# A change to a kernel

A Trainium2 kernel in raw Bass. Each change is traced through the code before it is run; then its result is given, and at the end why.

## The inputs

From the reference program:

~~~python
kernel_name = 'mk_conv_attn_hybrid_d2_conv_nhwc256_r4_432037'
~~~

The reference program's inputs, by name, type and shape:

~~~text
x: float32 [4, 16, 16, 64]
L0_conv_offset_w: float32 [3, 3, 64, 27]
L0_conv_offset_b: float32 [1, 1, 1, 27]
L0_conv_dcn_weight: float32 [64, 64, 3, 3]
L1_attn_w_qkv: float32 [768, 64]
L1_attn_w_out: float32 [64, 256]
L1_attn_b_out: float32 [64]
L1_attn_w1: float32 [256, 64]
L1_attn_wv: float32 [256, 64]
L1_attn_w2: float32 [64, 256]
L1_attn_ln1_g: float32 [64]
L1_attn_ln1_b: float32 [64]
L1_attn_ln2_g: float32 [64]
L1_attn_ln2_b: float32 [64]
L1_ffn_U_i: float32 [64, 64]
L1_ffn_V_i: float32 [64, 64]
L1_ffn_b_i: float32 [64]
L1_ffn_U_f: float32 [64, 64]
L1_ffn_V_f: float32 [64, 64]
L1_ffn_b_f: float32 [64]
L1_ffn_U_c: float32 [64, 64]
L1_ffn_V_c: float32 [64, 64]
L1_ffn_b_c: float32 [64]
L1_ffn_U_o: float32 [64, 64]
L1_ffn_V_o: float32 [64, 64]
L1_ffn_b_o: float32 [64]
~~~

## The kernel

This version passes the check below. Parts that the changes do not touch are left out, as marked.

~~~python
from contextlib import ExitStack
import numpy as np
import concourse.bass as bass
from concourse import mybir
F32 = mybir.dt.float32
BF16 = mybir.dt.bfloat16
ALU = mybir.AluOpType
ACT = mybir.ActivationFunctionType
AX = mybir.AxisListType
P = 128
B, SIDE, C = 4, 16, 64
N = SIDE * SIDE
TAPS = 9
OFFS = 3 * TAPS
OFFS2 = 2 * OFFS
ZC = TAPS * C // 2
HALVES = N // P
NHEADS, HD = 8, 32
HG = NHEADS * HD // P
HPG = NHEADS // HG
DFF = 256
FT = DFF // P
TT = 32
NT = N // TT
STEPS = TT
HC = C // 2
RING = 2 * STEPS
HATS_AT = 3
FIRST = EXP_TABLE = -3
QUERIES = -2
BLOCKS = (-2, -1, 0, 2)
HEADS = (12, 20)
GELU_TABLE = 19
PROJECT = 20
PROJECTED = 21
WIDEN = 22
GELU = 23
NARROW = 25
NARROWED = 26
STATS = (22, 26, 28)
AGGR = (23, 26, 28)
CENTRED = (24, 27)
SCALED = (24, 28, 29)
CELL_INPUT = 30
CELL_READY = 31
LEAD = 32
OUT_LAG = 1
GN_EPS = LN_EPS = 1e-5
COLS_LOAD = 4608
COLS_GROUPS = 4096
COLS_LN = 5632
COLS_TURN = 256
COLS_TURNED = 2048
NS_STEP = 820
NS_FILL = 54
NS_TABLE = 900
MOST = 3 * 512
COLS_EARLY = 512
NS_SCORES, NS_TURN, NS_WEIGH, NS_QUERIES = 535, 274, 290, 480
NS_PROJECT, NS_WIDEN, NS_NARROW, NS_INPUT, NS_PRELOAD, NS_STATES = 430, 545, 420, 140, 600, 210
K_ID, K_PAIR = 0, P
K_BASE = K_PAIR + P
K_GRID = K_BASE + HALVES * TAPS * 2
K_END = K_GRID + SIDE
CW_OW, CW_OB = 0, TAPS * OFFS2
CW_END = CW_OB + 1
AW_QKV, AW_OUT, AW_W1, AW_WV = 0, 768, 768 + HG * C, 768 + HG * C + DFF
AW_W2 = AW_WV + DFF
AW_BO = AW_W2 + FT * C
AW_END = AW_BO + 1
LW_V, LW_U, LW_END = 0, 3 * C, 6 * C
VEC_BO, VEC_G1, VEC_B1, VEC_G2, VEC_B2 = range(5)
def hybrid_kernel(nc, x_fm2, x_fm, conv_w, dcn_w, attn_w, lstm_w, vecs, consts, out):
    ctx = ExitStack()
    with ctx:
        def sb(name, shape, dt=F32):
            return ctx.enter_context(nc.sbuf_tensor(name, shape, dt))
        def bank(name):
            return ctx.enter_context(nc.psum_tensor(name, [P, 512], F32))
        def sem(name):
            return ctx.enter_context(nc.semaphore(name))
        X2 = sb("X2", [P, 2, N])
        X = sb("X", [C, B, N])
        CW = sb("CW", [P, CW_END])
        DW = sb("DW", [P, 2, TAPS * C])
        AW = sb("AW", [P, AW_END])
        LW = sb("LW", [C + 1, LW_END])
        VEC = sb("VEC", [P, 5, C])
        K = sb("K", [P, K_END])
# ... lines 90 to 93 left out
        OW = CW[:, CW_OW:CW_OB].rearrange("p (t o) -> p t o", t=TAPS)
        OB = CW[0:OFFS2, CW_OB:CW_OB + 1]
# ... lines 96 to 101 left out
        XN = sb("XN", [P, 2, SIDE + 2, SIDE + 2])
        XC = sb("XC", [P, 2, N])
        OM = sb("OM", [OFFS2, 2, N])
        POS = sb("POS", [P, 2, B, TAPS, HALVES])
        MK = sb("MK", [P, B, TAPS, HALVES])
        HAT = sb("HAT", [P, 2, B, TAPS, HALVES, SIDE])
        A = sb("A", [P, 4, HALVES, N])
        AT = sb("AT", [P, 4, 2, HALVES, P])
        Z = sb("Z", [P, 2, B, TAPS, C])
# ... lines 111 to 115 left out
        Y = sb("Y", [P, NT, C])
        YB = sb("YB", [P, NT, C])
        TB = sb("TB", [P, NT, C])
        YF = sb("YF", [P, B, N])
        KF = sb("KF", [P, HG, B, N])
        V = sb("V", [P, B, HALVES, NHEADS * HD])
        QB = sb("QB", [P, HG, B, HPG, TT])
        nmax = sb("nmax", [P, 2])
        rinv = sb("rinv", [P, 2])
        E = sb("E", [P, 2, N])
        ET = sb("ET", [P, 2, HALVES, P])
        O = sb("O", [P, HG, TT, B])
        AY = sb("AY", [P, P])
        R1 = sb("R1", [P, C])
        R2 = sb("R2", [P, C])
        X1 = sb("X1", [P, C])
        GE = sb("GE", [P, FT, P])
        FF = sb("FF", [P, FT, P])
        st = sb("st", [P, 3, 6])
        mv = sb("mv", [P, 3, 2])
        rs = sb("rs", [P, 3, 1])
        half_neg = sb("half_neg", [P, NT])
        T1 = sb("T1", [P, NT, C])
        LN3 = sb("LN3", [P, C])
        XT = sb("XT", [C + 1, NT, TT, B])
        VW = sb("VW", [P, 3, C])
        UW = sb("UW", [C + 1, 3, C])
        H = sb("H", [P, RING, B])
        SA = sb("SA", [C, 2, B, 3])
        TO = sb("TO", [C, B])
        OUT = sb("OUT", [P, 2, C])
        FB = sb("FB", [P, 512], BF16)
        banks = [bank(f"bank{i}") for i in range(8)]
        b_misc, b_om, b_omt = banks[0], banks[1], banks[2]
        b_z = banks[3:8] + banks[0:1]
        b_at = banks[1:4]
        b_cv = banks[4:6]
        b_t0 = (banks[0], banks[6])
        b_c0, b_c1, b_cs, b_s0, b_s1, b_et, b_pv, b_t = banks
        b_cell = [b_c0, b_c1]
        b_s = [b_s0, b_s1]
        b_v = [b_t, b_c0, b_c1, b_pv]
        rsum = [b_s[i][:, N:N + 1] for i in range(2)]
        CS = b_cs[C:P, 0:3 * B].rearrange("p (b q) -> p b q", q=3)
        TC = b_cs[C:P, 3 * B:4 * B]
        ld_x, ld_x1, ld_cw, ld_dw, ld_aw, ld_lw, ld_k, ld_v, zeroed, fb_zero, cs_zero = (sem(n) for n in (
            "ld_x", "ld_x1", "ld_cw", "ld_dw", "ld_aw", "ld_lw", "ld_k", "ld_v", "zeroed", "fb_zero", "cs_zero"))
        v_link = sem("v_link")
        p_link = sem("p_link")
        gn_sent, gn_avg, gn_var, gn_rs, xn_done, xc_done = (sem(n) for n in (
            "gn_sent", "gn_avg", "gn_var", "gn_rs", "xn_done", "xc_done"))
        om_mm, om_low, om_sb, omt_done, mask_act, dist, hat_abs, hat_act = (sem(n) for n in (
            "om_mm", "om_low", "om_sb", "omt_done", "mask_act", "dist", "hat_abs", "hat_act"))
        z_mm, z_sb, a_done, at_mm, at_sb, cv_mm, t0f_done = (sem(n) for n in (
# ... lines 170 to 175 left out
        yf_mm = sem("yf_mm")
        y_mm, r_done, ay_done, h_mm, ge_done, ff_done, ff_mm, t_mv, t_rs, t1_done, ln3_done, xt_mm, xt_done = (
            sem(n) for n in ("y_mm", "r_done", "ay_done", "h_mm", "ge_done", "ff_done", "ff_mm", "t_mv",
                             "t_rs", "t1_done", "ln3_done", "xt_mm", "xt_done"))
        centred, x1_done = sem("centred"), sem("x1_done")
        st_done = sem("st_done")
        tp_link = sem("tp_link")
        lw_done, ig_mm, o_mm, gates, o_gate, u_done, cell, tanh_c, h_done = (sem(n) for n in (
            "lw_done", "ig_mm", "o_mm", "gates", "o_gate", "u_done", "cell", "tanh_c", "h_done"))
        out_mm, out_add, stored = (sem(n) for n in ("out_mm", "out_add", "stored"))
        block = ctx.enter_context(nc.Block())
        GROUPS = [(b, k) for b in range(B) for k in range(TAPS)]
        UNITS = [(hg, b) for hg in range(HG) for b in range(B)]
        NU = len(UNITS)
        LAST = NT * STEPS
        def start(m):
            return m * STEPS - LEAD
        def at(g):
            return [(m, g - start(m)) for m in range(NT) if FIRST <= g - start(m) < LEAD]
        def leaving(g):
            m, o = divmod(g - OUT_LAG, STEPS)
            return m - 1 if o == 0 and 1 <= m <= NT else None
        VALUES_AT = (QUERIES, QUERIES + 1, 0, 1)
        VALUES_OUT_AT = (QUERIES, QUERIES + 1, 2, 3)
        SCORES_AT = [2 * u for u in range(NU)]
        EXP_AT = [2 * u + 1 for u in range(NU)]
        SUM_AT = [2 * u + 2 for u in range(NU)]
        TURN_AT = [2 * u + 3 for u in range(NU)]
        TURNED_AT = [2 * u + 4 for u in range(NU)]
        WEIGH_AT = [2 * u + 5 for u in range(NU)]
        EVERY = range(start(0) + FIRST, LAST + OUT_LAG + 2)
        def gate_out(m, gate, rows, cols):
            half, place = ((0, 0), (0, P), (C, 0))[gate]
            return b_cell[m % 2][half + rows.start:half + rows.stop, place + cols.start:place + cols.stop]
        @block.sync
        def _(sp):
            sp.dma_start(X2[:], x_fm2).then_inc(ld_x, 16)
            sp.dma_start(CW[:], conv_w).then_inc(ld_cw, 16)
            sp.dma_start(DW[:], dcn_w).then_inc(ld_dw, 16)
            sp.dma_start(AW[:], attn_w).then_inc(ld_aw, 16)
            sp.dma_start(VEC[:], vecs.rearrange("(o v) c -> o v c", o=1).to_broadcast([P, 5, C])).then_inc(ld_v, 16)
            for m in range(NT):
                sp.wait_ge(out_add, m + 1)
                if m >= 1:
                    sp.wait_ge(stored, 16 * m)
                sp.dma_start(out[m], OUT[:, m % 2, :]).then_inc(stored, 16)
            sp.wait_ge(stored, NT * 16)
        @block.gpsimd
        def _(pool):
            def link(ins, n=[0]):
                n[0] += 1
                ins.then_inc(p_link, 1)
                pool.wait_ge(p_link, n[0])
            nc.gpsimd.memset(XN[:], 0.0).then_inc(zeroed, 1)
            nc.gpsimd.memset(half_neg[:], -0.5).then_inc(zeroed, 1)
            nc.gpsimd.memset(H[:], 0.0).then_inc(zeroed, 1)
            nc.gpsimd.memset(VW[:], 0.0).then_inc(zeroed, 1)
            nc.gpsimd.memset(XT[:], 1.0).then_inc(zeroed, 1)
            nc.gpsimd.memset(SA[:], 1.0).then_inc(zeroed, 1)
            nc.gpsimd.memset(YF[:], 0.0).then_inc(zeroed, 1)
            nc.gpsimd.memset(AY[:], 0.0).then_inc(zeroed, 1)
            nc.gpsimd.memset(QB[:], 0.0).then_inc(zeroed, 1)
            pool.wait_ge(zeroed, 9)
            nc.gpsimd.memset(SA[:, 0, :, 0], 0.0).then_inc(zeroed, 1)
            pool.wait_ge(gn_var, 1)
            link(nc.gpsimd.tensor_scalar(gvar[:], gvar[:], GN_EPS, None, ALU.add))
            nc.gpsimd.tensor_tensor(grs[:, :, 0], gvar[:, :, 0], half_neg[:, 0:2], ALU.pow).then_inc(gn_rs, 1)
            pool.wait_ge(ld_lw, 16)
            for g, s in ((0, 0.5), (1, 1.0), (2, 0.5)):
                nc.gpsimd.tensor_scalar(VW[0:C, g, :], LW[0:C, LW_V + C * g:LW_V + C * (g + 1)], 0.5 * s, None,
                                        ALU.mult).then_inc(lw_done, 1)
                nc.gpsimd.tensor_scalar(UW[:, g, :], LW[:, LW_U + C * g:LW_U + C * (g + 1)], s, None,
                                        ALU.mult).then_inc(lw_done, 1)
            for i in range(2):
                half = slice(4 * i, 4 * i + 4)
                pool.wait_ge(ln0_mv, 4 * (i + 1))
                link(nc.gpsimd.tensor_scalar(rs0[:, half, 0], mv0[:, half, 1], LN_EPS, None, ALU.add))
                nc.gpsimd.tensor_tensor(rs0[:, half, 0], rs0[:, half, 0], half_neg[:, half], ALU.pow).then_inc(ln0_rs, 1)
            pool.wait_ge(ld_v, 16)
            pool.wait_ge(t0_sb, 2)
            nc.gpsimd.tensor_tensor(TB[:], T0[:], VEC[:, VEC_B2:VEC_B2 + 1, :].to_broadcast([P, NT, C]),
                                    ALU.add).then_inc(yb_done, 1)
            pool.wait_ge(y_done, NT)
            nc.gpsimd.tensor_tensor(YB[:], Y[:], VEC[:, VEC_BO:VEC_BO + 1, :].to_broadcast([P, NT, C]),
                                    ALU.add).then_inc(yb_done, 1)
            def inverse_root(m, j):
                i = 3 * m + j + 1
                pool.wait_ge(t_mv, i)
                nc.gpsimd.tensor_scalar(rs[:, j, :], mv[:, j, 1:2], LN_EPS, None, ALU.add).then_inc(tp_link, 1)
                pool.wait_ge(tp_link, i)
                nc.gpsimd.tensor_tensor(rs[:, j, :], rs[:, j, :], half_neg[:, 0:1], ALU.pow).then_inc(t_rs, 1)
            def normalised(m, u):
                i = NU * m + u
                pool.wait_ge(e_inv, i + 1)
                nc.gpsimd.tensor_scalar(E[:, i % 2, :], E[:, i % 2, :], rinv[:, i % 2:i % 2 + 1], 1.0, ALU.mult, ALU.mult
                                        ).then_inc(e_norm, 1)
            for g in EVERY:
                for m, o in at(g):
                    if m > 0 and o in SUM_AT:
                        normalised(m, SUM_AT.index(o))
                    if o in AGGR:
                        inverse_root(m, AGGR.index(o))
        @block.tensor
        def _(pe):
            def fill(cols, idle):
                while cols >= 128:
                    n = min(cols, 512)
                    nc.tensor.matmul(idle[:, 0:n], FB[:, 0:P], FB[:, 0:n], start=True, stop=True)
                    cols -= n
# ... lines 285 to 288 left out
            nc.tensor.matmul(b_misc[:, 0:4], pair, gme[:].rearrange("p j s -> p (j s)"),
                             start=True, stop=True).then_inc(gn_avg, 1)
            fill(COLS_GROUPS, banks[7])
            pe.wait_ge(ld_cw, 16)
# ... lines 293 to 299 left out
            def z(i):
                b, pt = divmod(i, 2)
                if i >= 3:
                    pe.wait_ge(z_sb, 2 * (i - 2))
                for m in range(2):
                    nc.tensor.matmul(b_z[2 * (i % 3) + m][:, 0:ZC],
                                     XC[:, b // 2, P * pt:P * (pt + 1)], DW[:, b % 2, ZC * m:ZC * (m + 1)],
                                     start=True, stop=True).then_inc(z_mm, 1)
            pe.wait_ge(ld_dw, 16)
            pe.wait_ge(xc_done, 2)
# ... lines 310 to 319 left out
            def turn(g):
                pe.wait_ge(a_done, g + 1)
                if g == 0:
                    pe.wait_ge(dist, 1)
                if g >= 3:
                    pe.wait_ge(at_sb, g - 2)
                for pt in range(2):
                    for h in range(HALVES):
                        q = 2 * pt + h
                        mm = nc.tensor.transpose(b_at[g % 3][:, P * q:P * (q + 1)],
                                                 A[:, g % 4, h, P * pt:P * (pt + 1)], ident)
                mm.then_inc(at_mm, 1)
            def gather(g):
                b, k = GROUPS[g]
                pe.wait_ge(at_sb, g + 1)
                if g == 0:
                    pe.wait_ge(z_sb, 4 * B)
                if k == 0 and b >= 2:
                    pe.wait_ge(t0f_done, 2 * (b - 1))
                for pt in range(2):
                    mm = nc.tensor.matmul(b_cv[b % 2][C * pt:C * (pt + 1), 0:N], Z[:, pt, b, k, :],
                                          AT[:, g % 4, pt, :, :], start=(k == 0), stop=(k == TAPS - 1))
                mm.then_inc(cv_mm, 1)
# ... lines 343 to 353 left out
            fill(COLS_LN, banks[7])
            for i in range(2):
                for n in range(4 * i, 4 * i + 4):
                    pe.wait_ge(y_done, n + 1)
                    mm = nc.tensor.transpose(banks[1 + i][0:C, P * (n % 4):P * (n % 4 + 1)], Y[:, n, :], ident)
                    fill(COLS_TURN, banks[7])
                mm.then_inc(yt_mm, 1)
            fill(COLS_TURNED, banks[7])
            pe.wait_ge(ld_aw, 16)
            pe.wait_ge(zeroed, 10)
            pe.wait_ge(yf_done, 2)
            for i in range(4):
                hg, m = divmod(i, 2)
                nc.tensor.matmul(banks[3 + i][:], AW[:, AW_QKV + 256 + P * hg:AW_QKV + 256 + P * (hg + 1)],
                                 YF[:, 2 * m:2 * m + 2, :], start=True, stop=True).then_inc(k_mm, 1)
            def values(b):
                if b == 3:
                    pe.wait_ge(k_sb, 4)
                for h in range(HALVES):
                    mm = nc.tensor.matmul(b_v[b][:, 256 * h:256 * (h + 1)], YF[:, b, P * h:P * (h + 1)],
                                          AW[:, AW_QKV + 512:AW_QKV + 768], start=True, stop=True)
                mm.then_inc(v_mm, 1)
            def queries(m):
                if m >= 1:
                    pe.wait_ge(et_sb, NU * m)
                else:
                    pe.wait_ge(k_sb, 3)
                for hg in range(HG):
                    mm = nc.tensor.matmul(b_et[:, P * hg:P * (hg + 1)], AW[:, AW_QKV + P * hg:AW_QKV + P * (hg + 1)],
                                          YF[:, :, TT * m:TT * (m + 1)], start=True, stop=True)
                mm.then_inc(q_mm, 1)
            def scores(m, u):
                hg, b = UNITS[u]
                i = NU * m + u
                if b == 0:
                    pe.wait_ge(q_done, NU * m + HPG * (hg + 1))
                if i >= 2:
                    pe.wait_ge(e_inv, i - 1)
                else:
                    pe.wait_ge(k_sb, 4)
                nc.tensor.matmul(b_s[i % 2][:, 0:N], QB[:, hg, b, :, :].rearrange("p h t -> p (h t)"), KF[:, hg, b, :],
                                 start=True, stop=True).then_inc(s_mm, 1)
            def turn_probs(m, u):
                i = NU * m + u
                if u == 0:
                    pe.wait_ge(q_done, NU * (m + 1))
                elif i >= 1:
                    pe.wait_ge(et_sb, i)
                pe.wait_ge(e_norm, i + 1)
                for h in range(HALVES):
                    mm = nc.tensor.transpose(b_et[:, P * h:P * (h + 1)], E[:, i % 2, P * h:P * (h + 1)], ident)
                mm.then_inc(et_mm, 1)
# ... lines 406 to 423 left out
            def project_turned(m):
                pe.wait_ge(o_done, HG * (m + 1))
                if m >= 1:
                    pe.wait_ge(xt_done, m)
                if m >= 2:
                    pe.wait_ge(out_add, m - 1)
                for hg in range(HG):
                    mm = nc.tensor.matmul(b_t[0:C, 0:P], AW[:, AW_OUT + C * hg:AW_OUT + C * (hg + 1)],
                                          O[:, hg, :, :].rearrange("p t b -> p (t b)"), start=(hg == 0), stop=(hg == HG - 1))
                mm.then_inc(yf_mm, 1)
            def project(m):
                for hg in range(HG):
                    mm = nc.tensor.matmul(b_pv[:, 0:C], O[:, hg, :, :].rearrange("p t b -> p (t b)"),
                                          AW[:, AW_OUT + C * hg:AW_OUT + C * (hg + 1)], start=(hg == 0), stop=(hg == HG - 1))
                mm.then_inc(y_mm, 1)
            def widen(m, part):
                dst = (b_t, b_pv)[part]
                if part == 0:
                    pe.wait_ge(ay_done, m + 1)
                else:
                    pe.wait_ge(r_done, 2 * m + 1)
                for j in range(FT):
                    w = AW_W1 + P * (FT * part + j)
                    mm = nc.tensor.matmul(dst[:, P * j:P * (j + 1)], AW[:, w:w + P], AY[:], start=True, stop=True)
                mm.then_inc(h_mm, 1)
            def narrow(m):
                pe.wait_ge(ff_done, m + 1)
                for j in range(FT):
                    mm = nc.tensor.matmul(b_t[:, 0:C], FF[:, j, :], AW[:, AW_W2 + C * j:AW_W2 + C * (j + 1)],
                                          start=(j == 0), stop=(j == FT - 1))
                mm.then_inc(ff_mm, 1)
            def turn_input(m):
                pe.wait_ge(ln3_done, m + 1)
                nc.tensor.transpose(b_t[0:C, 0:P], LN3[:], ident).then_inc(xt_mm, 1)
            def turn_states(m):
                pe.wait_ge(h_done, STEPS * (m + 1))
                pe.wait_ge(xt_done, min(m + 2, NT))
                r = slice(STEPS * (m % 2), STEPS * (m % 2) + STEPS)
                nc.tensor.transpose(b_t[:, 0:C], H[0:C, r, :].rearrange("p s b -> p (s b)"), ident[0:C, 0:C]
                                    ).then_inc(out_mm, 1)
            def preload(m):
                pe.wait_ge(xt_done, m + 1)
                if m >= 2:
                    pe.wait_ge(gates, STEPS * (m - 1))
                    pe.wait_ge(o_gate, STEPS * (m - 1))
                else:
                    pe.wait_ge(v_sb, B)
                    pe.wait_ge(lw_done, 6)
                    pe.wait_ge(zeroed, 10)
                for gate in range(3):
                    nc.tensor.matmul(gate_out(m, gate, slice(0, C), slice(0, P)), UW[:, gate, :],
                                     XT[:, m, :, :].rearrange("p s b -> p (s b)"), start=(gate != 1), stop=True,
                                     skip_group_check=True)
            def switched(g):
                return any(o in (EXP_TABLE + 1, GELU_TABLE + 1) for _, o in at(g))
            def planned(g):
                ns = 0
                for m, o in at(g):
                    ns += NS_QUERIES * (o == QUERIES) + NS_SCORES * (o in SCORES_AT) + NS_WEIGH * (o in WEIGH_AT)
                    ns += NS_TURN * (o in TURN_AT) + NS_PROJECT * (o in (PROJECT, PROJECTED))
                    ns += NS_WIDEN * (o in (WIDEN, WIDEN + 1)) + NS_NARROW * (o == NARROW)
                    ns += NS_INPUT * (o == CELL_INPUT) + NS_PRELOAD * (o == CELL_READY)
                return ns + NS_STATES * (leaving(g) is not None) - NS_TABLE * switched(g)
            def beside(g):
                for m, o in at(g):
                    if o == CELL_INPUT:
                        turn_input(m)
                    if o == CELL_READY:
                        preload(m)
                    if o == QUERIES:
# ... lines 494 to 513 left out
                if leaving(g) is not None:
                    turn_states(leaving(g))
            def gate_sums(m, s, gate):
                for r in (slice(0, HC), slice(HC, C)):
                    mm = nc.tensor.matmul(gate_out(m, gate, r, slice(B * s, B * (s + 1))), VW[0:C, gate, r],
                                          H[0:C, (STEPS * m + s - 1) % RING, :], start=False, stop=True,
                                          skip_group_check=True)
                return mm
# ... lines 522 to 540 left out
        def _(act):
            act.dma_start(K[:], consts).then_inc(ld_k, 16)
            act.dma_start(X[:], x_fm).then_inc(ld_x1, 16)
            act.dma_start(LW[:], lstm_w).then_inc(ld_lw, 16)
            act.wait_ge(gn_rs, 1)
            act.wait_ge(xn_done, 2)
            for j in range(2):
                nc.scalar.copy(XC[:, j, :].rearrange("p (y x) -> p y x", y=SIDE), XN[:, j, 1:SIDE + 1, 1:SIDE + 1]
                               ).then_inc(xc_done, 1)
            def z_out(i):
                b, pt = divmod(i, 2)
                for m in range(2):
                    act.wait_ge(z_mm, 2 * i + m + 1)
                    nc.scalar.copy(Z[:, pt, b, :, :].rearrange("p k f -> p (k f)")[:, ZC * m:ZC * (m + 1)],
                                   b_z[2 * (i % 3) + m][:, 0:ZC]).then_inc(z_sb, 1)
            act.wait_ge(om_mm, 1)
            for j in range(2):
                nc.scalar.activation(OM[:, j, :], b_om[0:OFFS2, N * j:N * (j + 1)], ACT.Identity, bias=OB
                                     ).then_inc(om_low, 1)
            z_out(0)
            act.wait_ge(omt_done, 1)
            for i in range(4):
                j, h = divmod(i, 2)
                src = b_omt[:, OFFS2 * i:OFFS2 * (i + 1)].rearrange("p (b o) -> p b o", b=2)[:, :, 18:27]
                nc.scalar.activation(MK[:, 2 * j:2 * j + 2, :, h], src, ACT.Tanh, scale=0.5).then_inc(mask_act, 1)
            def hats_abs(b):
                v = HAT[:, :, b, :, :, :].rearrange("p d k h v -> p d (k h v)")
                act.wait_ge(dist, b + 1)
                nc.scalar.activation(v, v, ACT.Abs).then_inc(hat_abs, 1)
            def hats_relu(b):
                v = HAT[:, :, b, :, :, :].rearrange("p d k h v -> p d (k h v)")
                act.wait_ge(hat_abs, b + 1)
                nc.scalar.activation(v, v, ACT.Relu, bias=1.0, scale=-1.0).then_inc(hat_act, 1)
            z_out(1)
# ... lines 575 to 579 left out
            for g, (b, k) in enumerate(GROUPS):
                if k == HATS_AT and b + 1 < B:
                    hats_abs(b + 1)
                if k == HATS_AT + 2 and b + 1 < B:
                    hats_relu(b + 1)
                act.wait_ge(at_mm, g + 1)
                if g >= 4:
                    act.wait_ge(cv_mm, g - 3)
                nc.scalar.copy(AT[:, g % 4, :, :, :].rearrange("p a h q -> p (a h q)"), b_at[g % 3][:]
                               ).then_inc(at_sb, 1)
            act.wait_ge(zeroed, 10)
            act.wait_ge(t0_mm, 2)
            nc.scalar.copy(T0[:, 4:8, :].rearrange("p n c -> p (n c)"), b_t0[1][:, 0:4 * C]).then_inc(t0_sb, 1)
            act.wait_ge(ln0_st, 1)
            nc.scalar.copy(T0[:, 0:4, :].rearrange("p n c -> p (n c)"), b_t0[0][:, 0:4 * C]).then_inc(t0_sb, 1)
            for i in range(2):
                act.wait_ge(yt_mm, i + 1)
                nc.scalar.copy(YF[0:C, :, P * i:P * (i + 1)].rearrange("p b q -> p q b"),
                               banks[1 + i][0:C, :].rearrange("p (q b) -> p q b", b=B)).then_inc(yf_done, 1)
            for i in range(4):
                hg, m = divmod(i, 2)
                act.wait_ge(k_mm, i + 1)
                nc.scalar.copy(KF[:, hg, 2 * m:2 * m + 2, :].rearrange("p b q -> p (b q)"), banks[3 + i][:]
                               ).then_inc(k_sb, 1)
            def blocks(m, part):
                act.wait_ge(q_mm, m + 1)
                if m >= 1:
                    act.wait_ge(s_mm, NU * m)
                hg = part // 2
                for h in range(2 * (part % 2), 2 * (part % 2) + 2):
                    r = slice(HD * h, HD * (h + 1))
                    nc.scalar.mul(QB[r, hg, :, h, :], b_et[r, P * hg:P * (hg + 1)].rearrange("p (b t) -> p b t", b=B),
                                  HD ** -0.5).then_inc(q_done, 1)
            def exponents(m, u):
                i = NU * m + u
                act.wait_ge(s_max, i + 1)
                if i >= 2:
                    act.wait_ge(et_mm, i - 1)
                nc.scalar.activation(E[:, i % 2, :], b_s[i % 2][:, 0:N], ACT.Exp, bias=nmax[:, i % 2:i % 2 + 1],
                                     accum_out=rsum[i % 2]).then_inc(e_done, 1)
            def turned(m, u):
                i = NU * m + u
                act.wait_ge(et_mm, i + 1)
                if i >= 2:
                    act.wait_ge(pv_mm, i - 1)
                nc.scalar.copy(ET[:, i % 2, :, :].rearrange("p h q -> p (h q)"), b_et[:, 0:N]).then_inc(et_sb, 1)
            def gelu(m):
                act.wait_ge(h_mm, 2 * m + 1)
                nc.scalar.activation(GE[:].rearrange("p j q -> p (j q)"), b_t[:, 0:FT * P], ACT.Gelu).then_inc(ge_done, 1)
            act.wait_ge(zeroed, 10)
            for g in EVERY:
                if 0 <= g < LAST:
                    m, s = divmod(g, STEPS)
                    act.wait_ge(ig_mm, g + 1)
                    nc.scalar.activation(SA[:, 0, :, 1:3].rearrange("p b g -> p g b"),
                                         b_cell[m % 2][0:C, 0:2 * P].rearrange("p (g s b) -> p g s b", g=2, b=B)[:, :, s, :],
                                         ACT.Tanh).then_inc(gates, 1)
                    act.wait_ge(o_mm, g + 1)
                    nc.scalar.activation(TO[:], gate_out(m, 2, slice(0, C), slice(B * s, B * (s + 1))), ACT.Tanh
                                         ).then_inc(o_gate, 1)
                    act.wait_ge(cell, g + 1)
                    nc.scalar.activation(TC, CS[:, :, 2], ACT.Tanh, scale=0.5).then_inc(tanh_c, 1)
                for m, o in at(g):
                    if o == EXP_TABLE:
                        nc.scalar.preload_act_table(ACT.Exp)
                    if o in BLOCKS:
                        blocks(m, BLOCKS.index(o))
                    if m == 0 and o in VALUES_OUT_AT[2:]:
                        b = VALUES_OUT_AT.index(o)
                        act.wait_ge(v_mm, b + 1)
                        nc.scalar.copy(V[:, b, :, :].rearrange("p h d -> p (h d)"), b_v[b][:]).then_inc(v_sb, 1)
                    if o in EXP_AT:
# ... lines 652 to 659 left out
        def _(dve):
            def link(ins, n=[0]):
                n[0] += 1
                ins.then_inc(v_link, 1)
                dve.wait_ge(v_link, n[0])
# ... lines 665 to 670 left out
                ins = nc.vector.bn_aggr(gmv[:, j, :], gstat[:, j, :])
            link(ins)
            nc.vector.tensor_copy(gme[:, :, 0:1], gmv[:, :, 0:1]).then_inc(gn_sent, 1)
            link(nc.vector.tensor_tensor(gsq[:], gmv[:, :, 0:1], gmv[:, :, 0:1], ALU.mult))
            nc.vector.tensor_tensor(gme[:, :, 1:2], gsq[:], gmv[:, :, 1:2], ALU.add).then_inc(gn_sent, 1)
            dve.wait_ge(gn_avg, 1)
            link(nc.vector.tensor_copy(gmv[:].rearrange("p j s -> p (j s)"), b_misc[:, 0:4]))
            link(nc.vector.tensor_tensor(gsq[:], gmv[:, :, 0:1], gmv[:, :, 0:1], ALU.mult))
            nc.vector.tensor_tensor(gvar[:], gmv[:, :, 1:2], gsq[:], ALU.subtract).then_inc(gn_var, 1)
            dve.wait_ge(zeroed, 10)
            dve.wait_ge(gn_rs, 1)
            for j in range(2):
                nc.vector.tensor_scalar(XN[:, j, 1:SIDE + 1, 1:SIDE + 1],
                                        X2[:, j, :].rearrange("p (y x) -> p y x", y=SIDE),
                                        gmv[:, j, 0:1], grs[:, j, :], ALU.subtract, ALU.mult).then_inc(xn_done, 1)
            for j in range(2):
                dve.wait_ge(om_low, j + 1)
                nc.vector.tensor_tensor(OM[:, j, :], b_om[C:C + OFFS2, N * j:N * (j + 1)], OM[:, j, :], ALU.add
                                        ).then_inc(om_sb, 1)
            dve.wait_ge(ld_k, 16)
            dve.wait_ge(omt_done, 1)
            dve.wait_ge(mask_act, 4)
            for i in range(4):
# ... lines 694 to 696 left out
                for bb in range(2):
                    ins = nc.vector.tensor_tensor(POS[:, :, 2 * j + bb, :, h].rearrange("p d k -> p k d"),
                                                  src[:, bb], base[:, h], ALU.add)
            link(ins)
            pos = POS[:].rearrange("p d b k h -> p (d b k h)")
            nc.vector.tensor_scalar(MK[:], MK[:], 0.5, 0.5, ALU.mult, ALU.add)
            link(nc.vector.tensor_scalar(pos, pos, 0.0, float(SIDE + 1), ALU.max, ALU.min))
            def distances(b):
                kh = TAPS * HALVES
                p_b = POS[:, :, b, :, :].rearrange("p d k h -> p d (k h)")
                nc.vector.tensor_tensor(HAT[:, :, b, :, :, :].rearrange("p d k h v -> p d (k h) v"),
                                        p_b[:, :, :, None].to_broadcast([P, 2, kh, SIDE]),
                                        grid[:, None, None, :].to_broadcast([P, 2, kh, SIDE]),
                                        ALU.subtract).then_inc(dist, 1)
            def masked(b):
                dve.wait_ge(hat_act, b + 1)
                v = HAT[:, 0, b, :, :, :].rearrange("p k h v -> p (k h) v")
                m = MK[:, b, :, :].rearrange("p k h -> p (k h)")
                link(nc.vector.tensor_tensor(v, v, m[:, :, None].to_broadcast([P, TAPS * HALVES, SIDE]), ALU.mult))
            def sampled(b):
                dve.wait_ge(cv_mm, TAPS * (b + 1))
                if b == 0:
                    dve.wait_ge(ld_x1, 16)
                low, high = (b_cv[b % 2][C * i:C * (i + 1), 0:N].rearrange("p (n t) -> p n t", t=TT) for i in range(2))
                nc.vector.tensor_tensor(T0F[:, :, :, b], low, X[:, b, :].rearrange("p (n t) -> p n t", t=TT), ALU.add
                                        ).then_inc(t0f_done, 1)
                dve.wait_ge(t0f_done, 2 * b + 1)
                nc.vector.tensor_tensor(T0F[:, :, :, b], high, T0F[:, :, :, b], ALU.add).then_inc(t0f_done, 1)
            distances(0)
            distances(1)
            for g, (b, k) in enumerate(GROUPS):
# ... lines 728 to 734 left out
                nc.vector.tensor_tensor(A[:, g % 4, :, :].rearrange("p h (y x) -> p h y x", y=SIDE),
                                        HAT[:, 0, b, k, :, :, None].to_broadcast(sh),
                                        HAT[:, 1, b, k, :, None, :].to_broadcast(sh), ALU.mult).then_inc(a_done, 1)
                if k == 7 and b >= 1:
                    sampled(b - 1)
# ... lines 740 to 759 left out
            def values_out(b):
                dve.wait_ge(v_mm, b + 1)
                nc.vector.tensor_copy(V[:, b, :, :].rearrange("p h d -> p (h d)"), b_v[b][:]).then_inc(v_sb, 1)
            def largest(m, u):
                i = NU * m + u
                dve.wait_ge(s_mm, i + 1)
                nc.vector.tensor_reduce(nmax[:, i % 2:i % 2 + 1], b_s[i % 2][:, 0:N], AX.X, ALU.max, negate=True
                                        ).then_inc(s_max, 1)
            def inverse_sum(m, u):
                i = NU * m + u
                dve.wait_ge(e_done, i + 1)
                if i >= 2:
                    dve.wait_ge(e_norm, i - 1)
                nc.vector.reciprocal(rinv[:, i % 2:i % 2 + 1], rsum[i % 2]).then_inc(e_inv, 1)
            def normalised(m, u):
                i = NU * m + u
                dve.wait_ge(e_inv, i + 1)
                nc.vector.tensor_scalar(E[:, i % 2, :], E[:, i % 2, :], rinv[:, i % 2:i % 2 + 1], None, ALU.mult
                                        ).then_inc(e_norm, 1)
            def heads_out(m, hg):
                dve.wait_ge(pv_mm, NU * m + B * (hg + 1))
                if m >= 1:
                    dve.wait_ge(y_mm, m)
                nc.vector.tensor_copy(O[:, hg, :, :].rearrange("p t b -> p b t"),
                                      b_pv[:, P * hg:P * (hg + 1)].rearrange("p (b t) -> p b t", b=B)).then_inc(o_done, 1)
            def norm_stats(m, j, src):
                nc.vector.bn_stats(st[:, j, :], src).then_inc(st_done, 1)
            def norm_aggr(m, j):
                dve.wait_ge(st_done, 3 * m + j + 1)
                nc.vector.bn_aggr(mv[:, j, :], st[:, j, :]).then_inc(t_mv, 1)
            def norm_apply(m, j, dst, src):
                dve.wait_ge(t_rs, 3 * m + j + 1)
                return nc.vector.tensor_scalar(dst, src, mv[:, j, 0:1], rs[:, j, :], ALU.subtract, ALU.mult)
            def centre(m, j, r, gain):
                dve.wait_ge(t_mv, 3 * m + j + 1)
                nc.vector.scalar_tensor_tensor(out=r, in0=r, scalar=mv[:, j, 0:1], in1=VEC[:, gain, :],
                                               op0=ALU.subtract, op1=ALU.mult).then_inc(centred, 1)
            def scale(m, j, dst, r, bias):
                dve.wait_ge(centred, 2 * m + j + 1)
                dve.wait_ge(t_rs, 3 * m + j + 1)
                return nc.vector.scalar_tensor_tensor(out=dst, in0=r, scalar=rs[:, j, :], in1=bias,
                                                      op0=ALU.mult, op1=ALU.add)
            def beside_gates(g):
                for m, o in at(g):
                    if m == 0 and o in VALUES_OUT_AT[:2]:
                        values_out(VALUES_OUT_AT.index(o))
                    if m == 0 and o == VALUES_OUT_AT[-1] + 3:
                        dve.wait_ge(v_sb, B)
                        nc.vector.memset(CS, 0.0).then_inc(cs_zero, 1)
                    if o in EXP_AT:
                        largest(m, EXP_AT.index(o))
                    if o in HEADS:
                        heads_out(m, HEADS.index(o))
                    if o == PROJECTED:
                        dve.wait_ge(yf_mm, m + 1)
                        nc.vector.tensor_scalar(AY[0:C, :], b_t[0:C, 0:P], AW[0:C, AW_BO:AW_BO + 1], None, ALU.add
                                                ).then_inc(ay_done, 1)
                    if o == WIDEN:
                        dve.wait_ge(y_mm, m + 1)
                        nc.vector.tensor_tensor(R1[:], b_pv[:, 0:C], YB[:, m, :], ALU.add).then_inc(r_done, 1)
                    if o == AGGR[0]:
                        norm_aggr(m, 0)
                    if o == CENTRED[0]:
                        centre(m, 0, R1[:], VEC_G1)
                    if o == SCALED[0]:
                        scale(m, 0, X1[:], R1[:], VEC[:, VEC_B1, :]).then_inc(x1_done, 1)
                    if o == NARROW:
                        dve.wait_ge(ge_done, m + 1)
                        dve.wait_ge(h_mm, 2 * m + 2)
                        nc.vector.tensor_tensor(FF[:].rearrange("p j q -> p (j q)"), b_pv[:, 0:FT * P],
                                                GE[:].rearrange("p j q -> p (j q)"), ALU.mult).then_inc(ff_done, 1)
                    if o == NARROWED:
                        dve.wait_ge(ff_mm, m + 1)
                        dve.wait_ge(x1_done, m + 1)
                        nc.vector.tensor_tensor(R2[:], b_t[:, 0:C], X1[:], ALU.add).then_inc(r_done, 1)
                    if o == STATS[1]:
                        dve.wait_ge(r_done, 2 * m + 2)
                        norm_stats(m, 1, R2[:])
                    if o == CENTRED[1]:
                        centre(m, 1, R2[:], VEC_G2)
                    if o == SCALED[1]:
                        scale(m, 1, T1[:, m, :], R2[:], TB[:, m, :]).then_inc(t1_done, 1)
                    if o == STATS[2]:
                        dve.wait_ge(t1_done, m + 1)
                        norm_stats(m, 2, T1[:, m, :])
                    if o == CELL_READY:
                        dve.wait_ge(xt_mm, m + 1)
                        nc.vector.tensor_copy(XT[0:C, m, :, :].rearrange("p t b -> p (t b)"), b_t[0:C, 0:P]
                                              ).then_inc(xt_done, 1)
                if leaving(g - 1) is not None:
                    m = leaving(g - 1)
                    dve.wait_ge(out_mm, m + 1)
                    if m >= 2:
                        dve.wait_ge(stored, 16 * (m - 1))
                    nc.vector.scalar_tensor_tensor(out=OUT[:, m % 2, :], in0=b_t[:, 0:C], scalar=0.5, in1=T1[:, m, :],
                                                   op0=ALU.mult, op1=ALU.add).then_inc(out_add, 1)
            def beside_tanh(g):
                for m, o in at(g):
                    if o in SUM_AT:
                        inverse_sum(m, SUM_AT.index(o))
                        if m == 0:
                            normalised(m, SUM_AT.index(o))
                    if o == STATS[0]:
                        dve.wait_ge(r_done, 2 * m + 1)
                        norm_stats(m, 0, R1[:])
                    if o == AGGR[1]:
                        norm_aggr(m, 1)
                    if o == AGGR[2]:
                        norm_aggr(m, 2)
                    if o == SCALED[2]:
                        norm_apply(m, 2, LN3[:], T1[:, m, :]).then_inc(ln3_done, 1)
            for g in EVERY:
                cell_step = 0 <= g < LAST
                if cell_step:
                    if g >= 1:
                        dve.wait_ge(h_done, g)
                    else:
                        dve.wait_ge(cs_zero, 1)
                    nc.vector.scalar_tensor_tensor(out=SA[:, 1, :, 2], in0=H[0:C, (g - 1) % RING, :], scalar=0.5,
                                                   in1=CS[:, :, 2], op0=ALU.mult, op1=ALU.mult).then_inc(u_done, 1)
                beside_gates(g)
                if cell_step:
                    dve.wait_ge(gates, g + 1)
                    dve.wait_ge(u_done, g + 1)
                    nc.vector.tensor_tensor_scan(CS.rearrange("p b q -> p (b q)"),
                                                 SA[:, 0, :, :].rearrange("p b q -> p (b q)"),
                                                 SA[:, 1, :, :].rearrange("p b q -> p (b q)"), 0.0,
                                                 op0=ALU.mult, op1=ALU.add).then_inc(cell, 1)
                beside_tanh(g)
                if cell_step:
                    dve.wait_ge(tanh_c, g + 1)
                    dve.wait_ge(o_gate, g + 1)
                    if g % STEPS == 0 and g >= RING:
                        dve.wait_ge(out_mm, g // STEPS - 1)
                    nc.vector.scalar_tensor_tensor(out=H[0:C, g % RING, :], in0=TO[:], scalar=1.0, in1=TC,
                                                   op0=ALU.add, op1=ALU.mult).then_inc(h_done, 1)
def shape_constants():
    k = np.zeros((P, K_END), np.float32)
    p = np.arange(P)
    k[p, K_ID + p] = 1.0
    k[:, K_PAIR:K_PAIR + P] = np.where(p[:, None] // 2 == p[None, :] // 2, 0.5, 0.0)
    base = np.zeros((P, HALVES, TAPS, 2), np.float32)
    for h in range(HALVES):
# ... lines 903 to 942 left out
def kernel(**inputs):
    import concourse.bacc as _bacc
    from concourse.bass_utils import run_bass_kernel_spmd as _run
    nc = _bacc.Bacc("TRN2", target_bir_lowering=False, num_devices=1)
    arrays = packed(inputs)
    args = [nc.dram_tensor(f"in_{n}", a.shape, F32, kind="ExternalInput").ap() for n, a in arrays.items()]
    out = nc.dram_tensor("out_0_dram", (NT, P, C), F32, kind="ExternalOutput").ap()
    hybrid_kernel(nc, *args, out)
    r = _run(nc, [{f"in_{n}": a for n, a in arrays.items()}], core_ids=[0])
    tiles = r.results[0]["out_0_dram"].reshape(NT, TT, B, C)
    return tiles.transpose(2, 0, 1, 3).reshape(B, SIDE, SIDE, C)
~~~

## The check

Each version is built for the chip and then run in the instruction-level simulator with its race detector on. The run must end, and the outputs must be finite and agree with the reference within bounds. A version can fail by a data race, a semaphore race, a deadlock, NaN or inf, wrong values, a read of memory that it has not written, or a refusal by the build. The simulator fills memory that was never written with NaN and refuses most reads of bytes that still belong to an earlier tile.

## Change 1, to the kernel above

~~~diff
--- before.py
+++ after.py
@@ -35,15 +35,15 @@
 PROJECTED = 21
 WIDEN = 22
 GELU = 23
-NARROW = 25
+NARROW = 24
 NARROWED = 26
-STATS = (22, 26, 28)
-AGGR = (23, 26, 28)
-CENTRED = (24, 27)
-SCALED = (24, 28, 29)
-CELL_INPUT = 30
-CELL_READY = 31
-LEAD = 32
+STATS = (22, 27, 29)
+AGGR = (23, 27, 30)
+CENTRED = (25, 28)
+SCALED = (26, 29, 31)
+CELL_INPUT = 31
+CELL_READY = 32
+LEAD = 33
 OUT_LAG = 1
 GN_EPS = LN_EPS = 1e-5
 COLS_LOAD = 4608
@@ -51,9 +51,9 @@
 COLS_LN = 5632
 COLS_TURN = 256
 COLS_TURNED = 2048
-NS_STEP = 820
+NS_STEP = 730
 NS_FILL = 54
-NS_TABLE = 900
+NS_TABLE = 620
 MOST = 3 * 512
 COLS_EARLY = 512
 NS_SCORES, NS_TURN, NS_WEIGH, NS_QUERIES = 535, 274, 290, 480
@@ -141,7 +141,6 @@
         VW = sb("VW", [P, 3, C])
         UW = sb("UW", [C + 1, 3, C])
         H = sb("H", [P, RING, B])
-        SA = sb("SA", [C, 2, B, 3])
         TO = sb("TO", [C, B])
         OUT = sb("OUT", [P, 2, C])
         FB = sb("FB", [P, 512], BF16)
@@ -156,8 +155,9 @@
         b_s = [b_s0, b_s1]
         b_v = [b_t, b_c0, b_c1, b_pv]
         rsum = [b_s[i][:, N:N + 1] for i in range(2)]
-        CS = b_cs[C:P, 0:3 * B].rearrange("p (b q) -> p b q", q=3)
-        TC = b_cs[C:P, 3 * B:4 * B]
+        IG = b_cs[:, 0:4 * B].rearrange("p (b q) -> p b q", q=4)
+        CS = b_cs[C:P, 4 * B:7 * B].rearrange("p (b q) -> p b q", q=3)
+        TC = b_cs[C:P, 7 * B:8 * B]
         ld_x, ld_x1, ld_cw, ld_dw, ld_aw, ld_lw, ld_k, ld_v, zeroed, fb_zero, cs_zero = (sem(n) for n in (
             "ld_x", "ld_x1", "ld_cw", "ld_dw", "ld_aw", "ld_lw", "ld_k", "ld_v", "zeroed", "fb_zero", "cs_zero"))
         v_link = sem("v_link")
@@ -205,7 +205,7 @@
         WEIGH_AT = [2 * u + 5 for u in range(NU)]
         EVERY = range(start(0) + FIRST, LAST + OUT_LAG + 2)
         def gate_out(m, gate, rows, cols):
-            half, place = ((0, 0), (0, P), (C, 0))[gate]
+            half, place = ((0, 0), (C, 0), (0, P))[gate]
             return b_cell[m % 2][half + rows.start:half + rows.stop, place + cols.start:place + cols.stop]
         @block.sync
         def _(sp):
@@ -231,12 +231,9 @@
             nc.gpsimd.memset(H[:], 0.0).then_inc(zeroed, 1)
             nc.gpsimd.memset(VW[:], 0.0).then_inc(zeroed, 1)
             nc.gpsimd.memset(XT[:], 1.0).then_inc(zeroed, 1)
-            nc.gpsimd.memset(SA[:], 1.0).then_inc(zeroed, 1)
             nc.gpsimd.memset(YF[:], 0.0).then_inc(zeroed, 1)
             nc.gpsimd.memset(AY[:], 0.0).then_inc(zeroed, 1)
             nc.gpsimd.memset(QB[:], 0.0).then_inc(zeroed, 1)
-            pool.wait_ge(zeroed, 9)
-            nc.gpsimd.memset(SA[:, 0, :, 0], 0.0).then_inc(zeroed, 1)
             pool.wait_ge(gn_var, 1)
             link(nc.gpsimd.tensor_scalar(gvar[:], gvar[:], GN_EPS, None, ALU.add))
             nc.gpsimd.tensor_tensor(grs[:, :, 0], gvar[:, :, 0], half_neg[:, 0:2], ALU.pow).then_inc(gn_rs, 1)
@@ -360,7 +357,7 @@
                 mm.then_inc(yt_mm, 1)
             fill(COLS_TURNED, banks[7])
             pe.wait_ge(ld_aw, 16)
-            pe.wait_ge(zeroed, 10)
+            pe.wait_ge(zeroed, 8)
             pe.wait_ge(yf_done, 2)
             for i in range(4):
                 hg, m = divmod(i, 2)
@@ -469,10 +466,10 @@
                 else:
                     pe.wait_ge(v_sb, B)
                     pe.wait_ge(lw_done, 6)
-                    pe.wait_ge(zeroed, 10)
+                    pe.wait_ge(zeroed, 8)
                 for gate in range(3):
                     nc.tensor.matmul(gate_out(m, gate, slice(0, C), slice(0, P)), UW[:, gate, :],
-                                     XT[:, m, :, :].rearrange("p s b -> p (s b)"), start=(gate != 1), stop=True,
+                                     XT[:, m, :, :].rearrange("p s b -> p (s b)"), start=(gate != 2), stop=True,
                                      skip_group_check=True)
             def switched(g):
                 return any(o in (EXP_TABLE + 1, GELU_TABLE + 1) for _, o in at(g))
@@ -587,7 +584,7 @@
                     act.wait_ge(cv_mm, g - 3)
                 nc.scalar.copy(AT[:, g % 4, :, :, :].rearrange("p a h q -> p (a h q)"), b_at[g % 3][:]
                                ).then_inc(at_sb, 1)
-            act.wait_ge(zeroed, 10)
+            act.wait_ge(zeroed, 8)
             act.wait_ge(t0_mm, 2)
             nc.scalar.copy(T0[:, 4:8, :].rearrange("p n c -> p (n c)"), b_t0[1][:, 0:4 * C]).then_inc(t0_sb, 1)
             act.wait_ge(ln0_st, 1)
@@ -626,13 +623,13 @@
             def gelu(m):
                 act.wait_ge(h_mm, 2 * m + 1)
                 nc.scalar.activation(GE[:].rearrange("p j q -> p (j q)"), b_t[:, 0:FT * P], ACT.Gelu).then_inc(ge_done, 1)
-            act.wait_ge(zeroed, 10)
+            act.wait_ge(zeroed, 8)
             for g in EVERY:
                 if 0 <= g < LAST:
                     m, s = divmod(g, STEPS)
                     act.wait_ge(ig_mm, g + 1)
-                    nc.scalar.activation(SA[:, 0, :, 1:3].rearrange("p b g -> p g b"),
-                                         b_cell[m % 2][0:C, 0:2 * P].rearrange("p (g s b) -> p g s b", g=2, b=B)[:, :, s, :],
+                    nc.scalar.activation(IG[:, :, 0:3:2],
+                                         b_cell[m % 2][:, B * s:B * (s + 1), None].to_broadcast([P, B, 2]),
                                          ACT.Tanh).then_inc(gates, 1)
                     act.wait_ge(o_mm, g + 1)
                     nc.scalar.activation(TO[:], gate_out(m, 2, slice(0, C), slice(B * s, B * (s + 1))), ACT.Tanh
@@ -677,7 +674,7 @@
             link(nc.vector.tensor_copy(gmv[:].rearrange("p j s -> p (j s)"), b_misc[:, 0:4]))
             link(nc.vector.tensor_tensor(gsq[:], gmv[:, :, 0:1], gmv[:, :, 0:1], ALU.mult))
             nc.vector.tensor_tensor(gvar[:], gmv[:, :, 1:2], gsq[:], ALU.subtract).then_inc(gn_var, 1)
-            dve.wait_ge(zeroed, 10)
+            dve.wait_ge(zeroed, 8)
             dve.wait_ge(gn_rs, 1)
             for j in range(2):
                 nc.vector.tensor_scalar(XN[:, j, 1:SIDE + 1, 1:SIDE + 1],
@@ -806,6 +803,8 @@
                     if m == 0 and o == VALUES_OUT_AT[-1] + 3:
                         dve.wait_ge(v_sb, B)
                         nc.vector.memset(CS, 0.0).then_inc(cs_zero, 1)
+                        nc.vector.memset(IG[0:C, :, 1], 0.0).then_inc(cs_zero, 1)
+                        nc.vector.memset(IG[0:C, :, 3], 1.0).then_inc(cs_zero, 1)
                     if o in EXP_AT:
                         largest(m, EXP_AT.index(o))
                     if o in HEADS:
@@ -828,20 +827,17 @@
                         dve.wait_ge(h_mm, 2 * m + 2)
                         nc.vector.tensor_tensor(FF[:].rearrange("p j q -> p (j q)"), b_pv[:, 0:FT * P],
                                                 GE[:].rearrange("p j q -> p (j q)"), ALU.mult).then_inc(ff_done, 1)
-                    if o == NARROWED:
-                        dve.wait_ge(ff_mm, m + 1)
-                        dve.wait_ge(x1_done, m + 1)
-                        nc.vector.tensor_tensor(R2[:], b_t[:, 0:C], X1[:], ALU.add).then_inc(r_done, 1)
                     if o == STATS[1]:
                         dve.wait_ge(r_done, 2 * m + 2)
                         norm_stats(m, 1, R2[:])
+                    if o == AGGR[2]:
+                        norm_aggr(m, 2)
                     if o == CENTRED[1]:
                         centre(m, 1, R2[:], VEC_G2)
                     if o == SCALED[1]:
                         scale(m, 1, T1[:, m, :], R2[:], TB[:, m, :]).then_inc(t1_done, 1)
-                    if o == STATS[2]:
-                        dve.wait_ge(t1_done, m + 1)
-                        norm_stats(m, 2, T1[:, m, :])
+                    if o == SCALED[2]:
+                        norm_apply(m, 2, LN3[:], T1[:, m, :]).then_inc(ln3_done, 1)
                     if o == CELL_READY:
                         dve.wait_ge(xt_mm, m + 1)
                         nc.vector.tensor_copy(XT[0:C, m, :, :].rearrange("p t b -> p (t b)"), b_t[0:C, 0:P]
@@ -864,26 +860,27 @@
                         norm_stats(m, 0, R1[:])
                     if o == AGGR[1]:
                         norm_aggr(m, 1)
-                    if o == AGGR[2]:
-                        norm_aggr(m, 2)
-                    if o == SCALED[2]:
-                        norm_apply(m, 2, LN3[:], T1[:, m, :]).then_inc(ln3_done, 1)
+                    if o == NARROWED:
+                        dve.wait_ge(ff_mm, m + 1)
+                        dve.wait_ge(x1_done, m + 1)
+                        nc.vector.tensor_tensor(R2[:], b_t[:, 0:C], X1[:], ALU.add).then_inc(r_done, 1)
+                    if o == STATS[2]:
+                        dve.wait_ge(t1_done, m + 1)
+                        norm_stats(m, 2, T1[:, m, :])
             for g in EVERY:
                 cell_step = 0 <= g < LAST
                 if cell_step:
                     if g >= 1:
                         dve.wait_ge(h_done, g)
                     else:
-                        dve.wait_ge(cs_zero, 1)
-                    nc.vector.scalar_tensor_tensor(out=SA[:, 1, :, 2], in0=H[0:C, (g - 1) % RING, :], scalar=0.5,
+                        dve.wait_ge(cs_zero, 3)
+                    nc.vector.scalar_tensor_tensor(out=IG[C:P, :, 1], in0=H[0:C, (g - 1) % RING, :], scalar=0.5,
                                                    in1=CS[:, :, 2], op0=ALU.mult, op1=ALU.mult).then_inc(u_done, 1)
                 beside_gates(g)
                 if cell_step:
                     dve.wait_ge(gates, g + 1)
                     dve.wait_ge(u_done, g + 1)
-                    nc.vector.tensor_tensor_scan(CS.rearrange("p b q -> p (b q)"),
-                                                 SA[:, 0, :, :].rearrange("p b q -> p (b q)"),
-                                                 SA[:, 1, :, :].rearrange("p b q -> p (b q)"), 0.0,
+                    nc.vector.tensor_tensor_scan(CS, IG[0:C, :, 1:4], IG[C:P, :, 0:3], 0.0,
                                                  op0=ALU.mult, op1=ALU.add).then_inc(cell, 1)
                 beside_tanh(g)
                 if cell_step:
~~~

### Trace

1. Hunks in order.
- Constants: `NARROW` 25→24, later norm slots, `CELL_INPUT` 31, `CELL_READY` 32, `LEAD` 33; planner numbers `NS_STEP`, `NS_TABLE`.
- `SA` (SBUF) is removed. `IG` is added in `b_cs` (banks[2]), partitions 0-127, columns 0-15. `CS` moves to columns 16-27 and `TC` to 28-31, both on partitions 64-127.
- `gate_out`: gate 1 moves to partitions 64-127, column 0; gate 2 to partitions 0-63, column 128.
- Two `SA` memsets and a wait go; `zeroed` waits become 8.
- `preload`: start is now `gate != 2`.
- ACT gates: writes `IG[:, :, 0:3:2]` from a broadcast of `b_cell[m % 2]`.
- DVE: two more `cs_zero` memsets; R2, LN3, stats 2 and aggr 2 swap between beside_gates and beside_tanh; u goes to `IG[C:P, :, 1]`; the scan takes both inputs from `IG`.

2. Count `zeroed`. The remaining memsets are XN, half_neg, H, VW, XT, YF, AY, QB, which is eight. Every printed wait says 8. The removed `pool.wait_ge(zeroed, 9)` only guarded SA. This closes.

3. Does the scan compute the same value? Before: in0 = (0, i, g), in1 = (1, 1, u), giving 1, i+1, g(i+1)+u. Now per b: in0 = `IG[0:C, :, 1:4]` = (0, i, 1) and in1 = `IG[C:P, :, 0:3]` = (g, u, g). States are g, i·g+u, i·g+u+g. The last equals g(i+1)+u, so `CS[:, :, 2]` agrees in algebra. The zero in q=1 resets each b.

4. Are all the IG bytes written first? Low q=1 and q=3 come from the memsets; low q=2 and high q=0, 2 from ACT; high q=1 from u. High q=3 is never read. `dve.wait_ge(cs_zero, 3)` covers CS and both memsets. The memsets sit at o=6, g=-27, after `dve.wait_ge(v_sb, B)`, beyond the yf copies out of banks[2]. No unwritten read.

5. Preload bits. Gate 0 with start clears the low quadrants of the bank; gate 1 with start clears the high ones; gate 2 without start finds clear bits at columns 128-255 and overwrites. This is the disjoint-column idiom, so the start flags are right.

6. Schedule, m=0 (start -33): R1 at o=22, stats 0 at 22, aggr 0 at 23, FF and NARROW at 24, centre at 25, X1 at 26 in beside_gates, R2 at 26 in beside_tanh. R2's `x1_done` wait therefore follows its producer. Stats 1 and aggr 1 run at 27, centre at 28, T1 at 29 in beside_gates, stats 2 at 29 in beside_tanh, aggr 2 at 30, LN3 at 31, XT copy at 32, and cell step 0 at o=33. Pool roots run at AGGR (23, 27, 30), each before its use. FF at 24 needs gelu of ACT step 23 and widen part 1 of step 23, both earlier. The lines of `beside` between are left out, so where `narrow` is called is not visible.

7. Middle tile m=1: start is -1, so o=32 is g=31, one step before its cell step at g=32. Tile 2 at g=31 has o=0. Tile 0 leaves at g=33: `turn_states(0)` waits xt_done 2, which DVE issues at g=31. Last tile m=7: start 191, XT at g=223, cell from g=224 to 255. No cycle appears in the waits printed.

8. Legality of the scan: both `IG[0:C, :, 1:4]` and `IG[C:P, :, 0:3]` lie in PSUM. The Trainium skill's PSUM page allows a VectorE instruction at most one tensor input from PSUM; a second one is read as zeros with no error. Before, both scan inputs were in SBUF. With in1 zero the states would be 0, 0, 0, so the cell would vanish. Whether this builder refuses or its simulator models the zeros is not shown. This is a real fault on the chip; its form here is open.

9. Bank use of `b_cs` in a step g. DVE waits `h_done` g, then u reads `CS[:, :, 2]` and writes `IG[C:P, :, 1]`: quadrants 2 and 3 of banks[2]. ACT waits `ig_mm` g+1 and writes `IG[:, :, 0:3:2]`: quadrants 0 to 3 of the same bank. Is there an edge between them? ACT has no `u_done` wait in the printed lines. The PE gate sums read H and VW only, so they need `h_done`, not u. The bytes are disjoint (q=1 against q=0, 2), but the bank and quadrants are the same. Earlier, gates wrote SBUF, and ACT touched `b_cs` only for TC after `cell`. The PSUM page has ScalarE and VectorE on one bank × quadrant colliding even at disjoint columns. The end of the PE loop is left out; an edge there from `u_done` would be needed to close this.

10. DVE work between: beside_gates(g) can also touch other banks, but the scan waits `gates` and `u_done`, so scan against gates is ordered. TC is written after `cell`, and the next u follows `h_done`, which follows `tanh_c`. Those orders hold.

11. Bank use of `b_cell`. ACT now reads `b_cell[m % 2][:, B*s:B*(s+1)]`, partitions 0-127, on `ig_mm`. Gate 2 sums have their own semaphore `o_mm` and now write partitions 0-63 at columns 128+4s. Example g=0: i at [0:64, 0:4], g at [64:128, 0:4], o at [0:64, 128:132], all bank `b_c0`. ACT waits only `ig_mm` 1 before reading the low quadrants; it waits `o_mm` afterwards. If the o sums follow the ig sums, as the split semaphores suggest, PE writes quadrants 0-1 while ACT reads them. Before, o lay in quadrants 2-3 while ACT read only 0-1, so the two could overlap safely. That separation has gone. The issuing lines are left out, so this rests on the printed semaphores.

12. Do byte-level hazards remain across steps? Gates of g+1 follow `h_done` g+1, which follows the scan of g, so IG is not overwritten early. The bytes themselves are ordered; the conflict is of banks.

13. Weighing. Values, counts and schedule hold. Two bank × quadrant overlaps appear: u against gates in `b_cs`, met at g=0 and at every step, and o sums against gates in the cell bank. The two-PSUM scan comes next, and could show as a refusal or as wrong values if it is modelled. The bank conflict is the best supported fault from the printed waits, so the forecast is a data race. A detector that judges by bytes alone would let both overlaps pass.

Verdict before the run: it fails with a data race (chance of passing: 36 in 100).

### Result

The version was refused by the build.

~~~text
AssertionError: tensor_tensor_scan: data0 and data1 cannot both be in PSUM
  line 947, in kernel: hybrid_kernel(nc, *args, out)
  line 656, in hybrid_kernel: @block.vector
  line 883, in _: nc.vector.tensor_tensor_scan(CS, IG[0:C, :, 1:4], IG[C:P, :, 0:3], 0.0,
~~~

## Trying a fix

Step 8 names this fault. The message's `data0` is `IG[0:C, :, 1:4]` and `data1` is `IG[C:P, :, 0:3]`, both in `b_cs`. A repair needs SBUF inputs starting in one quadrant, so `g` must move to partitions 0-63 beside `u`.

~~~diff
--- before.py
+++ after.py
@@ -156,5 +156,6 @@
         b_v = [b_t, b_c0, b_c1, b_pv]
         rsum = [b_s[i][:, N:N + 1] for i in range(2)]
-        IG = b_cs[:, 0:4 * B].rearrange("p (b q) -> p b q", q=4)
+        IG = sb("IG", [P, B, 3])
+        GU = sb("GU", [C, B, 3])
         CS = b_cs[C:P, 4 * B:7 * B].rearrange("p (b q) -> p b q", q=3)
         TC = b_cs[C:P, 7 * B:8 * B]
@@ -629,6 +630,5 @@
                     m, s = divmod(g, STEPS)
                     act.wait_ge(ig_mm, g + 1)
-                    nc.scalar.activation(IG[:, :, 0:3:2],
-                                         b_cell[m % 2][:, B * s:B * (s + 1), None].to_broadcast([P, B, 2]),
+                    nc.scalar.activation(IG[:, :, 1], b_cell[m % 2][:, B * s:B * (s + 1)],
                                          ACT.Tanh).then_inc(gates, 1)
                     act.wait_ge(o_mm, g + 1)
@@ -804,6 +804,6 @@
                         dve.wait_ge(v_sb, B)
                         nc.vector.memset(CS, 0.0).then_inc(cs_zero, 1)
-                        nc.vector.memset(IG[0:C, :, 1], 0.0).then_inc(cs_zero, 1)
-                        nc.vector.memset(IG[0:C, :, 3], 1.0).then_inc(cs_zero, 1)
+                        nc.vector.memset(IG[0:C, :, 0], 0.0).then_inc(cs_zero, 1)
+                        nc.vector.memset(IG[0:C, :, 2], 1.0).then_inc(cs_zero, 1)
                     if o in EXP_AT:
                         largest(m, EXP_AT.index(o))
@@ -875,5 +875,5 @@
                     else:
                         dve.wait_ge(cs_zero, 3)
-                    nc.vector.scalar_tensor_tensor(out=IG[C:P, :, 1], in0=H[0:C, (g - 1) % RING, :], scalar=0.5,
+                    nc.vector.scalar_tensor_tensor(out=GU[:, :, 1], in0=H[0:C, (g - 1) % RING, :], scalar=0.5,
                                                    in1=CS[:, :, 2], op0=ALU.mult, op1=ALU.mult).then_inc(u_done, 1)
                 beside_gates(g)
@@ -881,5 +881,8 @@
                     dve.wait_ge(gates, g + 1)
                     dve.wait_ge(u_done, g + 1)
-                    nc.vector.tensor_tensor_scan(CS, IG[0:C, :, 1:4], IG[C:P, :, 0:3], 0.0,
+                    link(nc.vector.tensor_copy(GU[:, :, 0:3:2], IG[C:P, :, 1:2].to_broadcast([C, B, 2])))
+                    nc.vector.tensor_tensor_scan(CS.rearrange("p b q -> p (b q)"),
+                                                 IG[0:C, :, :].rearrange("p b q -> p (b q)"),
+                                                 GU[:].rearrange("p b q -> p (b q)"), 0.0,
                                                  op0=ALU.mult, op1=ALU.add).then_inc(cell, 1)
                 beside_tanh(g)
~~~

Both scan inputs now start at SBUF partition 0: (0, i, 1) and (g, u, g). `link` orders the copy before the scan, and `u_done` covers the middle element. `IG` and `GU` take 24 floats per partition, as `SA` did. The overlap of `u` with the gates in `b_cs` goes too. The likely overlap of step 11, output sums beside the gate read in `b_cell`, remains and may be reported as a race; left-out lines are the other risk. A pass is somewhat more likely. Chance of passing: 66 in 100.

The patched version failed with a data race.

~~~text
PsumBankConflict: PSUM bank conflict (core 0): Activation READ(bank0) and the earlier PE WRITE(bank0) both use PSUM bank 0, partitions 0-31, and nothing orders them: the earlier instruction is PE instruction #464 and engine Activation is only synchronized with PE instructions through #463. Two engines may not access one 2048-byte PSUM bank within the same 32-partition quadrant at the same time, reads included and whether or not their bytes overlap (here partitions 0-31 on PE and 0-127 on Activation): the bank is one single-ported RAM per partition and the hardware does not arbitrate. On trn2 the NEFF runs to completion and NRT reports TRAINIUM_NC_ERROR_TYPE_PSUM_COLLISION (NRT_EXEC_COMPLETED_WITH_ERR, code 1004), a colliding read can return corrupted data and a colliding Activation or DVE write is mostly dropped; measured for every pairing of a PE write, an Activation read or write and a DVE read or write in one block, clean across quadrants and across banks. Order the two with a semaphore wait, or put them on different banks. (neuron-cc's scheduler fences such pairs, in a pass conco
~~~

### A second try, on top of the first

The scan refusal is gone; the bank overlap that it hid, suspected in step 11, now shows. PE instruction #464 writes `bank0`, partitions 0-31, while `Activation` reads partitions 0-127 and is synchronized only through #463. `bank0` is `b_c0`, the cell bank. `gate_out` now puts gate 2 on partitions 0-63, so #464 is likely the first half of its sums, with #463 the last matmul that `ig_mm` counts. The activation that writes `IG` waits only for `ig_mm`; its `o_mm` wait comes afterwards. The `gate_out` change took away the old separation: output sums on partitions 64-127, gate read on 0-63. The message is cut. A repair can order read and sums. Moving `act.wait_ge(o_mm, g + 1)` before the read does so for every step and both cell banks, with no new wait on PE.

~~~diff
--- before.py
+++ after.py
@@ -630,7 +630,7 @@
                     m, s = divmod(g, STEPS)
                     act.wait_ge(ig_mm, g + 1)
+                    act.wait_ge(o_mm, g + 1)
                     nc.scalar.activation(IG[:, :, 1], b_cell[m % 2][:, B * s:B * (s + 1)],
                                          ACT.Tanh).then_inc(gates, 1)
-                    act.wait_ge(o_mm, g + 1)
                     nc.scalar.activation(TO[:], gate_out(m, 2, slice(0, C), slice(B * s, B * (s + 1))), ACT.Tanh
                                          ).then_inc(o_gate, 1)
~~~

All sums of a step now finish before either gate activation reads the cell bank, and the next step's sums need `h_done`, which follows both reads. No count changes. A cycle would need the output sums to wait for `gates` of their own step, and the missing order between the two engines speaks against that. A later bank conflict around the shifted schedule, in `b_t` or in the left-out PE calls, could still show, but the printed waits there hold, so a pass is likely. Chance of passing: 77 in 100.

The patched version passed the check.

The pass confirms that the message's two engines are now ordered; nothing ran on a chip. Moving the `o_mm` wait cures the fault and gives up the overlap of the output sums with the gate read. The build proved the first patch's scan legal, but "needs SBUF inputs starting in one quadrant" is too strict: one input may stay in PSUM, and then `g` need not move. The first patch also takes the gates' output back to SBUF and adds a copy in each step. Which matmuls #463 and #464 are was inferred from the printed semaphores and `gate_out`; the lines that issue the sums in each step are left out. No run tested the shifted schedule alone.

## Why change 1 failed

Two rules decide the case. The builder refuses a `tensor_tensor_scan` with two PSUM inputs, and the Trainium skill's PSUM page allows a VectorE instruction at most one tensor input from PSUM. Before the change `SA`, an SBUF buffer, held both inputs.

The second rule is that two engines may not use one PSUM bank in the same 32-partition quadrant without an order between them, even on disjoint bytes. Before the change the output sums lay on partitions 64-127 and the gate read covered 0-63, so quadrants kept them apart. The new `gate_out` removed that separation, and the refusal hid it.

On a chip. The build refuses this version, so no program exists and nothing reaches a chip.

The trace in hindsight. Step 8 found the deciding fact, that both scan inputs lie in PSUM, then left "its form here is open". Step 13 ranked it behind two bank overlaps and forecast a data race. The scan's operands are fixed in the printed code and a refusal by the build comes before any run, so this fault should have led.

Step 11 was right about the output sums: the run of the first patch reported that conflict. The patched version orders the two. Step 9's overlap, `u` against the gate write in `b_cs`, was never run, because the first patch put `IG` and `GU` in SBUF. The arithmetic of step 3 and the count of eight in step 2 hold.

To carry over. When a VectorE operand pair moves from an SBUF buffer to a view of a PSUM bank, count the instruction's PSUM tensor inputs; a second one in `tensor_tensor_scan` is refused at build and comes before any hazard that needs a run. When a matmul output then moves to other partitions, check again which engines share its bank and quadrant, and which wait orders them.
